# A change to a kernel

A Trainium2 kernel in raw Bass. Each change is traced through the code before it is run; then its result is given, and at the end why.

## The inputs

From the reference program:

~~~python
kernel_name = 'mk_gnn_ffn_d1_gnn_r8_ab80e1'
~~~

The reference program's inputs, by name, type and shape:

~~~text
x: float32 [12500, 256]
src: int32 [212500]
dst: int32 [212500]
edge_weight: float32 [212500]
L0_gnn_W: float32 [256, 256]
L0_gnn_b: float32 [256]
L0_ffn_Wr: float32 [256, 8]
L0_ffn_br: float32 [8]
L0_ffn_W1: float32 [8, 256, 256]
L0_ffn_b1: float32 [8, 256]
L0_ffn_g1: float32 [8, 256]
L0_ffn_be1: float32 [8, 256]
L0_ffn_m1: float32 [8, 256]
L0_ffn_v1: float32 [8, 256]
L0_ffn_W2: float32 [8, 256, 256]
L0_ffn_b2: float32 [8, 256]
L0_ffn_g2: float32 [8, 256]
L0_ffn_be2: float32 [8, 256]
L0_ffn_m2: float32 [8, 256]
L0_ffn_v2: float32 [8, 256]
L0_ffn_Wo: float32 [8, 256, 256]
L0_ffn_bo: float32 [8, 256]
~~~

## The kernel

This version passes the check below. Parts that the changes do not touch are left out, as marked.

~~~python
from contextlib import ExitStack
import concourse.bass as bass
from concourse import mybir
F32 = mybir.dt.float32
F32R = mybir.dt.float32r
I32 = mybir.dt.int32
ALU = mybir.AluOpType
ACT = mybir.ActivationFunctionType
AX_X = mybir.AxisListType.X
P = 128
D = 256
KT = D // P
E = 8
N = 12500
NE = 212500
NT = 125
TILES = N // NT
GT = 4
GN = GT * NT
G = TILES // GT
C = 18
WIN = C * P
PC = 3
PT = C // PC
PG = PT * GT
PS = PG // E
GR = 6
SR = 3
AHEAD = 2
LEAD = PG + PG // 2
ROWS = 125
COLS = NE // ROWS
SE = 125
SELF = -(-(N - NT + WIN) // P)
XN = 5
XC = N // NT // XN
XB = 8
LN_EPS = 1e-5
BN_EPS = 1e-3
NPAR = 5
def gnn_experts(nc, x, src, dst, edge_weight, W, b, Wr, br, W1, b1, g1, be1, m1, v1,
                W2, b2, g2, be2, m2, v2, Wo, bo, out):
    xn_table = nc.dram_tensor("xn_table", [N, D], F32).ap()
    sum_table = nc.dram_tensor("sum_table", [N + P, D], F32).ap()
    self_src = nc.dram_tensor("self_src", [NE], I32).ap()
    self_dst = nc.dram_tensor("self_dst", [NE], I32).ap()
    self_w = nc.dram_tensor("self_w", [NE], F32).ap()
    with ExitStack() as ctx:
        def sb(name, shape, dt=F32):
            return ctx.enter_context(nc.sbuf_tensor(name, shape, dt))
        def sem(name):
            return ctx.enter_context(nc.semaphore(name))
        with ExitStack() as early:
            xbuf = early.enter_context(nc.sbuf_tensor("xbuf", [P, XB, XN * D], F32))
            dstrows = early.enter_context(nc.sbuf_tensor("dstrows", [P, COLS], I32))
            below = early.enter_context(nc.sbuf_tensor("below", [P, COLS], F32))
            dst_all = early.enter_context(nc.sbuf_tensor("dst_all", [ROWS, COLS], I32))
            next_i = early.enter_context(nc.sbuf_tensor("next_i", [ROWS, 1], I32))
            start_row = early.enter_context(nc.sbuf_tensor("start_row", [1, 2, TILES + 1], F32))
            self_i = early.enter_context(nc.sbuf_tensor("self_i", [P, 2, SELF], I32))
            self_f = early.enter_context(nc.sbuf_tensor("self_f", [P, SELF], F32))
            part_i = early.enter_context(nc.sbuf_tensor("part_i", [P, 1], I32))
            edge_i = early.enter_context(nc.sbuf_tensor("edge_i", [SE, 3], I32))
            edge_w = early.enter_context(nc.sbuf_tensor("edge_w", [SE, 1], F32))
            dst_row = early.enter_context(nc.sbuf_tensor("dst_row", [SE, SE], I32))
            same = early.enter_context(nc.sbuf_tensor("same", [SE, 4, SE], F32))
            edge_f = early.enter_context(nc.sbuf_tensor("edge_f", [SE, 8], F32))
            node_i = early.enter_context(nc.sbuf_tensor("node_i", [P, NT], I32))
            thr_i = early.enter_context(nc.sbuf_tensor("thr_i", [P, TILES], I32))
            thrp_i = early.enter_context(nc.sbuf_tensor("thrp_i", [P, 1], I32))
            row_hit = early.enter_context(nc.sbuf_tensor("row_hit", [P, TILES], F32))
            bn_row = [early.enter_context(nc.sbuf_tensor(f"bn_row{n}", [NPAR * E * KT, P], F32)) for n in (1, 2)]
            bn_col = [early.enter_context(nc.sbuf_tensor(f"bn_col{n}", [P, NPAR * E * KT], F32)) for n in (1, 2)]
# ... lines 74 to 103 left out
        with ExitStack() as early:
            hot = early.enter_context(nc.sbuf_tensor("hot", [P, SR, PC, NT], F32))
# ... lines 106 to 122 left out
        with ExitStack() as early:
            b_row = early.enter_context(nc.sbuf_tensor("b_row", [1, D], F32))
            b_half = early.enter_context(nc.sbuf_tensor("b_half", [1, 2, D], F32R))
            bo_sb = early.enter_context(nc.sbuf_tensor("bo_sb", [E, D], F32))
            bo_half = early.enter_context(nc.sbuf_tensor("bo_half", [E, 2, D], F32R))
# ... lines 128 to 132 left out
        def ps(name):
            return ctx.enter_context(nc.psum_tensor(name, [P, 512], F32))
# ... lines 135 to 138 left out
        ps_mix = ps("ps_mix")
# ... lines 140 to 175 left out
        s_aggn = sem("agg_copied")
# ... lines 177 to 192 left out
        s_bo = sem("bo_product_done")
        s_boy = sem("bo_added")
        s_l1 = sem("layer1_done")
        s_h1 = sem("h1_hi_done")
# ... lines 197 to 201 left out
        s_y = sem("y_added")
        s_out = sem("y_stored")
        BODY_STEPS = 16
# ... lines 205 to 219 left out
        FULL, NO_SECOND, LAST = (True, True, True), (True, False, True), (False, False, False)
        def has_pieces(parts, s):
            return parts[0] if s < E // 2 else parts[1]
        def gathered_count(g, r):
            return 16 * PC * (PG // GR) * g + 16 * PC * (r // GR + 1)
        def split_count(g, s, u):
            return PS * (E * g + s) + u + 1
# ... lines 227 to 232 left out
            def load_x(c):
                if c >= XB:
                    sp.wait_ge(s_xout[c % XB], 16 * (c // XB))
                sp.dma_start(xbuf[0:NT, c % XB, :], x_v[:, c * XN * D:(c + 1) * XN * D]).then_inc(s_xin[c % XB], 16)
# ... lines 237 to 252 left out
            def load_lists(start, i, lists):
                for to, of in zip((idx, win_dst, win_w), lists):
                    sp.dma_start(to[:, i, :], of[bass.ds(start, WIN)].rearrange("(p c) -> p c", c=C)
                                 ).then_inc(s_win[i], 16)
            def start_of(tile):
                return sp.value_load(starts[0:1, bass.ds(tile, 1)], min_val=0, max_val=NE - WIN)
# ... lines 259 to 279 left out
                def load_edges(first):
                    edges = bass.ds(first, SE)
                    for to, of in ((edge_i[:, 0:1], src), (edge_i[:, 1:2], dst), (edge_w[:], edge_weight)):
                        sp.dma_start(to, of[edges].rearrange("(p o) -> p o", o=1)).then_inc(s_gin, 16)
                    sp.dma_start(dst_row[:], dst[edges].unsqueeze(0).broadcast_to([SE, SE])).then_inc(s_gin, 16)
# ... lines 285 to 295 left out
            def load_window(tile, i):
                start = start_of(tile)
                with sp.If(general_sp > 0):
                    load_lists(start, i, (self_src, self_dst, self_w))
                with sp.Else():
                    load_lists(start, i, (src, dst, edge_weight))
# ... lines 302 to 314 left out
            def load_x1(g):
                sp.dma_start(x1[:], x_t[bass.ds(g, 1)].rearrange("o p t d -> (o p) t d")).then_inc(s_x1in, 16)
# ... lines 317 to 320 left out
            def store_y(g):
                sp.wait_ge(s_y, GT * E * g + GT * E)
                sp.dma_start(out_t[bass.ds(g, 1)].rearrange("o p t d -> (o p) t d"), y).then_inc(s_out, 16)
            def body(g, parts, first=False):
                for s in range(0, E, 2):
                    if s == 2 and not first:
                        store_y(g - 1)
                    if parts == FULL:
                        tile = 2 + AHEAD + s // 2
                        sp.wait_ge(s_piece, PT * GT * g + PT * (tile + 1))
                        load_window(GT * g + GT + tile, tile % GT)
                    if parts[2] and s == 2:
                        sp.wait_ge(s_y, GT * E * g + GT)
                        load_x1(g + 1)
# ... lines 335 to 412 left out
            def deviations(n, half, wanted):
                act.wait_ge(s_var, wanted)
                nc.scalar.activation(small[0:NT, half, 3, 0:n], small[0:NT, half, 2, 0:n], ACT.Sqrt,
                                     bias=eps[0:NT, 0:1]).then_inc(s_dev, 1)
# ... lines 417 to 437 left out
            def weights_hi(n):
                act.wait_ge(s_wraw[n % 2], 16 * (n // 2 + 1))
                if n == 0:
                    nc.scalar.copy(gw_hi[:].rearrange("p k d -> p (k d)"), nat[:, 0, 0:KT * D]).then_inc(s_whi, 1)
                    return
                layer, pair = divmod(n - 1, 4)
                nc.scalar.copy(w_hi[layer][:, 2 * pair:2 * pair + 2].rearrange("p e k d -> p (e k d)"),
                               nat[:, n % 2, :]).then_inc(s_whi, 1)
            def copy_agg(tile, i):
                act.wait_ge(s_piece, PT * tile + PT)
                nc.scalar.copy(agg[:, i, :], ps_agg[0:NT, i % 2 * D:(i % 2 + 1) * D]).then_inc(s_aggn, 1)
            def rows_hi_of(q, r, gathered):
                i, u = r // PT % GT, r % PT
                act.wait_ge(s_gath[r % GR], gathered)
                act.wait_ge(s_piece, q - SR + 1)
                for c in range(PC):
                    k = u * PC + c
                    last = nc.scalar.activation(rows_hi[:, r % SR, c, :], gath[:, r % GR, c, :], ACT.Copy,
                                                scale=win_w[:, i, k:k + 1])
                last.then_inc(s_rhi, 1)
            def slot_rows_hi(g, s, us=range(PS)):
                for u in us:
                    r = LEAD + PS * s + u
                    rows_hi_of(PG * g + r, r, gathered_count(g, r))
            def split_hi(g, done, hi, out_sem, k):
                act.wait_ge(done, KT * g + k + 1)
                nc.scalar.copy(hi[:, k, :], ps_mix[:, 0:GN]).then_inc(out_sem, 1)
# ... lines 465 to 498 left out
                def copy_done(s):
                    if has_pieces(parts, s) and s % 2 == 1:
                        i = (s // 2 + 2) % GT
                        if i == 0:
                            act.wait_ge(s_ta, KT * g + 2 * KT)
                        copy_agg(GT * g + GT + 2 + s // 2, i)
# ... lines 505 to 510 left out
                    def rows(n):
                        for of, u in now[:n]:
                            slot_rows_hi(g, of, [u])
                        del now[:n]
# ... lines 515 to 546 left out
        def _(dve):
            steps = [0]
            def setup(ins):
                ins.then_inc(s_setup, 1)
                steps[0] += 1
                dve.wait_ge(s_setup, steps[0])
# ... lines 553 to 564 left out
            def layer_norm_stats(n, half, src_of, link):
                for m in range(n):
                    last = v.bn_stats(stat[0:NT, m, :], src_of(m))
                link(last)
                st = stat[0:NT, 0:n, :]
                sm = [small[0:NT, half, q, 0:n] for q in range(4)]
                v.tensor_tensor(sm[0], st[:, :, 1], st[:, :, 4], ALU.add)
                v.tensor_tensor(sm[1], st[:, :, 1], st[:, :, 4], ALU.subtract)
                link(v.tensor_tensor(sm[2], st[:, :, 2], st[:, :, 5], ALU.add))
                link(v.scalar_tensor_tensor(sm[3], sm[1], 0.25, sm[1], ALU.mult, ALU.mult))
                return v.scalar_tensor_tensor(sm[2], sm[2], 1.0 / D, sm[3], ALU.mult, ALU.add)
            def layer_norm_affine(n, half, j, link):
                sm = [small[0:NT, half, q, 0:n] for q in range(4)]
                link(v.reciprocal(affine[0:NT, 0, j:j + n], sm[3]))
                return v.scalar_tensor_tensor(affine[0:NT, 1, j:j + n], sm[0], -0.5, affine[0:NT, 0, j:j + n],
                                              ALU.mult, ALU.mult)
# ... lines 581 to 643 left out
                dve.wait_ge(s_starts, 1)
                v.tensor_copy(starts[:], thr_i[0:1, :]).then_inc(s_gstarts, 1)
                v.tensor_copy(edge_f[:, 0:1], part_i[0:SE, :]).then_inc(s_gstep, 1)
                dve.wait_ge(s_gstep, 1)
                v.tensor_scalar(same[:, 0, :], node_f[0:SE, 0:SE], edge_f[:, 0:1], None, ALU.is_lt)
                v.tensor_scalar(edge_f[:, 1:2], edge_f[:, 0:1], float(N), None, ALU.add).then_inc(s_gstep, 1)
                dve.wait_ge(s_gstep, 2)
                with dve.Fori(0, NE // SE) as c:
                    done = [0]
                    def glink(ins):
                        ins.then_inc(s_gloop, 1)
                        done[0] += 1
                        dve.wait_ge(s_gloop, c * 6 + done[0])
                    dve.wait_ge(s_gin, c * 64 + 64)
                    glink(v.tensor_copy(edge_f[:, 2:3], edge_i[:, 1:2]))
                    glink(v.tensor_scalar(same[:, 1, :], dst_row[:], edge_f[:, 2:3], None, ALU.is_equal))
                    v.tensor_scalar(same[:, 2, :], dst_row[:], edge_f[:, 2:3], edge_w[:], ALU.is_equal, ALU.mult)
                    glink(v.tensor_tensor(same[:, 3, :], same[:, 1, :], same[:, 0, :], ALU.mult))
                    glink(v.tensor_reduce(edge_f[:, 3:4], same[:, 3, :], AX_X, ALU.max))
                    glink(v.tensor_tensor(edge_f[:, 4:5], edge_f[:, 1:2], edge_f[:, 2:3], ALU.subtract))
                    glink(v.tensor_tensor(edge_f[:, 5:6], edge_f[:, 4:5], edge_f[:, 3:4], ALU.mult))
                    v.tensor_tensor(edge_i[:, 2:3], edge_f[:, 5:6], edge_f[:, 2:3], ALU.add).then_inc(s_gsame, 1)
                    dve.wait_ge(s_gmm, c + 1)
                    v.tensor_copy(gath[0:SE, 1, 0, :], ps_mix[0:SE, 0:D]).then_inc(s_gsum, 1)
                    assert done[0] == 6
            def stage(g, tile, i):
                dve.wait_ge(s_win[i], 48 * g + 48)
                return v.tensor_scalar(rel[:, i, :], win_dst[:, i, :], thr_f[:, bass.ds(tile, 1)], None, ALU.subtract)
            def onehot_weighted(q, r):
                i, u = r // PT % GT, r % PT
                dve.wait_ge(s_piece, q - SR + 1) if not (isinstance(q, int) and q < SR) else None
                for c in range(PC):
                    k = u * PC + c
                    last = v.tensor_scalar(hot[:, r % SR, c, :], node_f[:], rel[:, i, k:k + 1],
                                           win_w[:, i, k:k + 1], ALU.is_equal, ALU.mult)
                last.then_inc(s_hot, 1)
            def onehot_of_split(q, r):
                i, u = r // PT % GT, r % PT
                dve.wait_ge(s_piece, q - SR + 1)
                v.tensor_tensor(hot_r[:, r % SR, :, :], node_f[:].unsqueeze(1).broadcast_to([P, PC, NT]),
                                rel[:, i, u * PC:(u + 1) * PC].unsqueeze(2).broadcast_to([P, PC, NT]),
                                ALU.is_equal).then_inc(s_hot, 1)
            def rows_lo_of(r, c, split):
                i, k = r // PT % GT, r % PT * PC + c
                if c == 0:
                    dve.wait_ge(s_rhi, split)
                last = v.scalar_tensor_tensor(rows_lo[:, r % SR, c, :], gath[:, r % GR, c, :],
                                              win_w[:, i, k:k + 1], rows_hi[:, r % SR, c, :].bitcast(F32),
                                              ALU.mult, ALU.subtract)
                if c == PC - 1:
                    last.then_inc(s_rlo, 1)
            def slot_steps(g, s):
                steps = [(onehot_of_split, (PG * g + LEAD + PS * s + u, LEAD + PS * s + u)) for u in range(PS)]
                return steps + [(rows_lo_of, (LEAD + PS * s + u, c, split_count(g, s, u)))
                                for u in range(PS) for c in range(PC)]
            def run(steps, count):
                for step, args in steps[:count]:
                    step(*args)
                del steps[:count]
            def lo_half(lo, whole, hi, lo_done):
                v.tensor_tensor(lo, whole, hi.bitcast(F32), ALU.subtract).then_inc(lo_done, 1)
            def add_x1(g, i):
                dve.wait_ge(s_wp, 2 * g + i + 1)
                v.tensor_tensor(x1[:, 2 * i:2 * i + 2, :], ps_mix[0:NT, :].rearrange("p (t d) -> p t d", t=2),
                                x1[:, 2 * i:2 * i + 2, :], ALU.add).then_inc(s_x1, 1)
            def norm(g):
                if not (isinstance(g, int) and g == 0):
                    dve.wait_ge(s_t2, KT * g)
                for i in range(GT):
                    last = v.tensor_scalar(xn2[:, i, :], x1[:, i, :], affine[0:NT, 0, i:i + 1],
                                           affine[0:NT, 1, i:i + 1], ALU.mult, ALU.add)
                last.then_inc(s_xn2, 1)
            weights_left = list(range(13))
            def split_weights():
                n = weights_left.pop(0)
                dve.wait_ge(s_whi, n + 1)
                if n == 0:
                    lo_half(gw_lo[:].rearrange("p k d -> p (k d)"), nat[:, 0, 0:KT * D],
                            gw_hi[:].rearrange("p k d -> p (k d)"), s_wlo)
                    return
                layer, pair = divmod(n - 1, 4)
                lo_half(w_lo[layer][:, 2 * pair:2 * pair + 2].rearrange("p e k d -> p (e k d)"), nat[:, n % 2, :],
                        w_hi[layer][:, 2 * pair:2 * pair + 2].rearrange("p e k d -> p (e k d)"), s_wlo)
            def pieces(tiles):
                for tile in tiles:
                    setup(stage(tile // GT, tile, tile % GT))
                    for u in range(PT):
                        onehot_weighted(tile * PT + u, tile * PT + u)
                        if weights_left and u < 3:
                            split_weights()
            pieces(range(GT))
            for k in range(KT):
                dve.wait_ge(s_tahi, k + 1)
                lo_half(agg_lo[:, k, :], ps_mix[:, 0:GN], agg_hi[:, k, :], s_talo)
            pieces(range(GT, GT + 1))
            dve.wait_ge(s_x1in, 16)
            for i in range(2):
                add_x1(0, i)
            dve.wait_ge(s_x1, 2)
            layer_norm_stats(GT, 0, lambda m: x1[:, m, :], setup).then_inc(s_var, 1)
            dve.wait_ge(s_dev, XC + 1)
            setup(layer_norm_affine(GT, 0, 0, setup))
            norm(0)
            pieces(range(GT + 1, GT + 2))
            setup(stage(1, GT + 2, 2))
            for k in range(KT):
                dve.wait_ge(s_x2hi, k + 1)
                lo_half(x2_lo[:, k, :], ps_mix[:, 0:GN], x2_hi[:, k, :], s_x2lo)
            run(slot_steps(0, 0), PS + PS * PC)
            def add_y(g, e, half, first=False):
                if e == 0 and half == 0 and not first:
                    dve.wait_ge(s_out, 16 * g)
                dve.wait_ge(s_l3, GT * (E * g + e) + 2 * half + 2)
                for i in range(2 * half, 2 * half + 2):
                    into = x1[:, i, :] if e == 0 else y[:, i, :]
                    v.scalar_tensor_tensor(y[:, i, :], ps_y[half][0:NT, i % 2 * D:(i % 2 + 1) * D],
                                           probs[:, i, e:e + 1], into, ALU.mult, ALU.add).then_inc(s_y, 1)
            def body(g, parts, base, first=False):
                done = [0]
                def link(ins):
                    ins.then_inc(s_step, 1)
                    done[0] += 1
                    dve.wait_ge(s_step, base + done[0])
                def link_after(ins, other_steps, count):
                    ins.then_inc(s_step, 1)
                    done[0] += 1
                    run(other_steps, count)
                    dve.wait_ge(s_step, base + done[0])
                def hidden_lo(s, layer, k):
                    hi, lo, hi_done, lo_done = ((h1_hi, h1_lo, s_h1, s_h1lo), (h2_hi, h2_lo, s_h2, s_h2lo))[layer]
                    dve.wait_ge(hi_done, KT * (E * g + s) + k + 1)
                    lo_half(lo[:, k, :], h_full[:, k, :], hi[:, k, :], lo_done)
                def softmax_shift():
                    dve.wait_ge(s_lg, g + 1)
                    if not first:
                        dve.wait_ge(s_y, GT * E * g)
                    halves = ps_mix[0:NT, 0:GT * 2 * E].rearrange("p (t h e) -> p t h e", h=2, e=E)
                    bias = br_all[:].unsqueeze(1).broadcast_to([NT, GT, E])
                    link(v.tensor_tensor(probs[:], halves[:, :, 0, :], bias, ALU.add))
                    link(v.tensor_tensor(probs[:], halves[:, :, 1, :], probs[:], ALU.add))
                    link(v.tensor_reduce(psmall[:, 0, :], probs[:], AX_X, ALU.max))
                    v.tensor_tensor(probs[:], probs[:], psmall[:, 0, :].unsqueeze(2).broadcast_to([NT, GT, E]),
                                    ALU.subtract).then_inc(s_lgs, 1)
                def softmax_sums(steps):
                    dve.wait_ge(s_exp, g + 1)
                    link_after(v.tensor_reduce(psmall[:, 1, :], probs[:], AX_X, ALU.add), steps, 1)
                    link_after(v.reciprocal(psmall[:, 1, :], psmall[:, 1, :]), steps, 1)
                def softmax_scale():
                    link(v.tensor_tensor(probs[:], probs[:], psmall[:, 1, :].unsqueeze(2).broadcast_to([NT, GT, E]),
                                         ALU.mult))
                    link(v.tensor_copy(probs_hi[:], probs[:]))
                    v.tensor_copy(probs_three[:, :, 0, :], probs_hi[:].bitcast(F32))
                    v.tensor_copy(probs_three[:, :, 2, :], probs_hi[:].bitcast(F32))
                    v.tensor_tensor(probs_three[:, :, 1, :], probs[:], probs_hi[:].bitcast(F32),
                                    ALU.subtract).then_inc(s_prob, 1)
                def add_bo(i):
                    dve.wait_ge(s_bo, 2 * g + i + 1)
                    dve.wait_ge(s_y, GT * E * g + (i + 1) * GT)
                    v.tensor_tensor(y[:, 2 * i:2 * i + 2, :], ps_mix[0:NT, :].rearrange("p (t d) -> p t d", t=2),
                                    y[:, 2 * i:2 * i + 2, :], ALU.add).then_inc(s_boy, 1)
                def sum_steps(s):
                    if not (parts == FULL if s == E else has_pieces(parts, s)):
                        return []
                    if s % 2 == 0:
                        tile = 2 + s // 2
                        link(stage(g + 1 + tile // GT, GT * g + GT + tile, tile % GT))
                    return slot_steps(g, s)
                def lo_of_agg(k):
                    dve.wait_ge(s_tahi, KT * g + KT + k + 1)
                    lo_half(agg_lo[:, k, :], ps_mix[:, 0:GN], agg_hi[:, k, :], s_talo)
                def lo_of_x2(k):
                    dve.wait_ge(s_x2hi, KT * g + KT + k + 1)
                    lo_half(x2_lo[:, k, :], ps_mix[:, 0:GN], x2_hi[:, k, :], s_x2lo)
                steps = []
                for s in range(E):
                    steps += sum_steps(s + 1) if s < E - 1 else []
                    hidden_lo(s, 0, 0)
                    if 0 < s < E - 1:
                        run(steps, 1)
                    hidden_lo(s, 0, 1)
                    if s == 0:
                        if not first:
                            for half in range(2):
                                add_y(g - 1, E - 1, half)
                        run(steps, PS)
                        softmax_shift()
                    if parts[2] and s == 6:
                        dve.wait_ge(s_dev, g + XC + 2)
                        link_after(layer_norm_affine(GT, 0, 0, lambda ins: link_after(ins, steps, 1)), steps, 1)
                        norm(g + 1)
                    if parts[2] and s == 7:
                        lo_of_x2(0)
                    if s == 2:
                        add_bo(0)
                        dve.wait_ge(s_boy, 2 * g + 1)
                    if 0 < s < E - 1:
                        run(steps, max(len(steps) - PS * PC, 0))
                    if parts[2] and s == 4:
                        lo_of_agg(0)
                    run(steps, 0 if s == E - 2 else 2 * PC if s == E - 1 else PC)
                    if parts[2] and s == 5:
                        dve.wait_ge(s_x1in, 16 * g + 32)
                        add_x1(g + 1, 0)
                    if s > 0:
                        add_y(g, s - 1, 0, first)
                    if s < E - 2:
                        run(steps, PC)
                    if s == E - 2:
                        hidden_lo(s, 1, 0)
                    if s > 0:
                        add_y(g, s - 1, 1)
                    if s == 2:
                        add_bo(1)
                        dve.wait_ge(s_boy, 2 * g + 2)
                    if parts[2] and s == 4:
                        lo_of_agg(1)
                    if parts[2] and s == 5:
                        add_x1(g + 1, 1)
                    if parts[2] and s == 7:
                        lo_of_x2(1)
                    if s == E - 1:
                        steps = sum_steps(E)
                        run(steps, PS)
                    if s == 0:
                        softmax_sums(steps)
                    if s == 1:
                        run(steps, 1)
                    if s != E - 2:
                        hidden_lo(s, 1, 0)
                        run(steps, PC if s == 2 else 2)
                    hidden_lo(s, 1, 1)
                    run(steps, PC if s == E - 2 else PS * PC)
                    if s == 0:
                        softmax_scale()
                    if parts[2] and s == 5:
                        dve.wait_ge(s_x1, 2 * g + 4)
                        layer_norm_stats(GT, 0, lambda m: x1[:, m, :], link).then_inc(s_var, 1)
                if parts == FULL:
                    assert done[0] == BODY_STEPS, done
                return done[0]
            body(0, FULL, 0, first=True)
            with dve.Fori(1, G - 2) as g:
                body(g, FULL, g * BODY_STEPS)
            n = body(G - 2, NO_SECOND, (G - 2) * BODY_STEPS)
            body(G - 1, LAST, (G - 2) * BODY_STEPS + n)
            for half in range(2):
                add_y(G - 1, E - 1, half)
        @block.tensor
        def _(pe):
            mm = nc.tensor.matmul
            pe.wait_ge(s_hit, 1)
            mm(ps_mix[0:TILES, 0:1], row_hit[0:ROWS, :], ones[0:ROWS, 0:1], start=True, stop=True).then_inc(s_rows, 1)
            pe.wait_ge(s_start, 1)
            mm(ps_mix[0:1, 0:TILES], find[0:TILES, 5:6], ident[0:TILES, 0:TILES], start=True, stop=True)
            mm(ps_mix[0:1, P:P + TILES], find[0:TILES, 4:5], ident[0:TILES, 0:TILES], start=True, stop=True)
            mm(ps_mix[0:1, 2 * P:2 * P + 1], find[0:ROWS, 8:9], ones[0:ROWS, 0:1],
               start=True, stop=True).then_inc(s_start_t, 1)
            n_small = 2 * NPAR + 4
            pe.wait_ge(s_small, 16 * n_small)
            pe.wait_ge(s_starts, 1)
            rows = NPAR * E * KT
            for n in range(2):
                last = mm(ps_mix[:, n * D:n * D + rows], bn_row[n][:], ident[0:rows, 0:rows], start=True, stop=True)
            last.then_inc(s_bnt, 1)
            pe.wait_ge(s_bn, 1)
            pe.wait_ge(s_flag, 1)
            general_pe = pe.value_load(general[0:1, 0:1], min_val=0, max_val=1)
            with pe.If(general_pe > 0):
                with pe.Fori(0, NE // SE) as c:
                    pe.wait_ge(s_grow, c * 16 + 16)
                    pe.wait_ge(s_gsame, c + 1)
                    mm(ps_mix[0:SE, 0:D], same[:, 2, :], gath[0:SE, 0, 0, :], start=True, stop=True).then_inc(s_gmm, 1)
            def product(out, hi_l, lo_l, hi_r, lo_r, start=True, stop=True):
                mm(out, hi_l, hi_r, start=start, stop=False)
                mm(out, hi_l, lo_r, start=False, stop=False)
                return mm(out, lo_l, hi_r, start=False, stop=stop)
            def sum_piece(q, r, gathered, split=None):
                tile, u = r // PT, r % PT
                o = ps_agg[0:NT, tile % 2 * D:(tile % 2 + 1) * D]
                pe.wait_ge(s_hot, q + 1)
                if split is None:
                    pe.wait_ge(s_gath[r % GR], gathered)
                    for c in range(PC):
                        last = mm(o, hot[:, r % SR, c, :], gath[:, r % GR, c, :],
                                  start=(u == 0 and c == 0), stop=(u == PT - 1 and c == PC - 1))
                else:
                    pe.wait_ge(s_rhi, split)
                    for c in range(PC):
                        mm(o, hot_r[:, r % SR, c, :], rows_hi[:, r % SR, c, :],
                           start=(u == 0 and c == 0), stop=False)
                    pe.wait_ge(s_rlo, split)
                    for c in range(PC):
                        last = mm(o, hot_r[:, r % SR, c, :], rows_lo[:, r % SR, c, :],
                                  start=False, stop=(u == PT - 1 and c == PC - 1))
                last.then_inc(s_piece, 1)
            def transpose_block(src_of, k, done):
                for i in range(GT):
                    last = nc.tensor.transpose(ps_mix[:, i * NT:(i + 1) * NT], src_of[:, i, k * P:(k + 1) * P],
                                               ident[0:NT, 0:NT])
                last.then_inc(done, 1)
            def w_product(i):
                for t in range(2):
                    tile = slice((2 * i + t) * NT, (2 * i + t + 1) * NT)
                    o = ps_mix[0:NT, t * D:(t + 1) * D]
                    mm(o, ones_r[:], b_pair[:], start=True, stop=False)
                    for k in range(KT):
                        last = product(o, agg_hi[:, k, tile], agg_lo[:, k, tile], gw_hi[:, k, :], gw_lo[:, k, :],
                                       start=False, stop=k == KT - 1)
                last.then_inc(s_wp, 1)
            for r in range(PG):
                if r >= PT and r % PT == 0:
                    pe.wait_ge(s_aggn, r // PT)
                sum_piece(r, r, gathered_count(0, r))
            pe.wait_ge(s_aggn, GT)
            transpose_block(agg, 0, s_ta)
            pe.wait_ge(s_talo, 1)
            transpose_block(agg, 1, s_ta)
            for r in range(PG, PG + PT):
                sum_piece(r, r, gathered_count(0, r))
            pe.wait_ge(s_talo, 2)
            pe.wait_ge(s_wlo, 1)
            pe.wait_ge(s_stacked, 16 * 5)
            w_product(0)
            pe.wait_ge(s_x1, 1)
            w_product(1)
            pe.wait_ge(s_aggn, GT + 1)
            for r in range(PG + PT, LEAD):
                sum_piece(r, r, gathered_count(0, r))
            pe.wait_ge(s_xn2, 1)
            transpose_block(xn2, 0, s_t2)
            pe.wait_ge(s_x2lo, 1)
            transpose_block(xn2, 1, s_t2)
            pe.wait_ge(s_wlo, 13)
            def output(g, e, first=False):
                for i in range(GT):
                    if i % 2 == 0 and not (first and e == 0):
                        pe.wait_ge(s_y, GT * (E * g + e) + i - 2)
                    o = ps_y[i // 2][0:NT, i % 2 * D:(i % 2 + 1) * D]
                    tile = slice(i * NT, (i + 1) * NT)
                    for k in range(KT):
                        if i == 0:
                            pe.wait_ge(s_h2, KT * (E * g + e) + k + 1)
                        mm(o, h2_hi[:, k, tile], w_hi[2][:, e, k, :], start=k == 0, stop=False)
                        mm(o, h2_hi[:, k, tile], w_lo[2][:, e, k, :], start=False, stop=False)
                        if i == 0:
                            pe.wait_ge(s_h2lo, KT * (E * g + e) + k + 1)
                        last = mm(o, h2_lo[:, k, tile], w_hi[2][:, e, k, :], start=False, stop=k == KT - 1)
                    last.then_inc(s_l3, 1)
            def body(g, parts, first=False):
                def layer(s, n):
                    ps_o, hi, lo, done = ((ps_h1, x2_hi, x2_lo, s_l1), (ps_h2, h1_hi, h1_lo, s_l2))[n]
                    if n == 0 and s == 0:
                        pe.wait_ge(s_x2lo, KT * g + KT)
                    if n == 1:
                        pe.wait_ge(s_h1lo, KT * (E * g + s) + KT)
                    if n == 0 and not (first and s == 0):
                        pe.wait_ge(s_h1, KT * (E * g + s))
                    if n == 1 and not (first and s == 0):
                        pe.wait_ge(s_h2, KT * (E * g + s))
                    for m in range(KT):
                        for k in range(KT):
                            cols = slice(m * P, (m + 1) * P)
                            last = product(ps_o[m][:, 0:GN], w_hi[n][:, s, k, cols], w_lo[n][:, s, k, cols],
                                           hi[:, k, :], lo[:, k, :], start=k == 0, stop=k == KT - 1)
                        last.then_inc(done, 1)
                def sums(s):
                    if has_pieces(parts, s):
                        if s % 2 == 0:
                            pe.wait_ge(s_aggn, GT * g + GT + s // 2 + 2)
                        for u in range(PS):
                            r = LEAD + PS * s + u
                            sum_piece(PG * g + r, r, gathered_count(g, r), split_count(g, s, u))
                def logits():
                    for i in range(GT):
                        o = ps_mix[0:NT, i * 2 * E:(i + 1) * 2 * E]
                        tile = slice(i * NT, (i + 1) * NT)
                        for k in range(KT):
                            pair = wr_pair[:, k, :, :].rearrange("p h e -> p (h e)")
                            mm(o, x2_hi[:, k, tile], pair, start=k == 0, stop=False)
                            last = mm(o, x2_lo[:, k, tile], pair, start=False, stop=k == KT - 1)
                    last.then_inc(s_lg, 1)
                def bo_product(i):
                    for t in range(2):
                        last = mm(ps_mix[0:NT, t * D:(t + 1) * D], probs_t[:, 2 * i + t, :], bo_three[:],
                                  start=True, stop=True)
                    last.then_inc(s_bo, 1)
                for s in range(E):
                    layer(s, 0)
                    if s == 0 and not first:
                        output(g - 1, E - 1)
                    if s < E - 1:
                        sums(s)
                    if s == 0:
                        logits()
                    if s == 2:
                        pe.wait_ge(s_pts, g + 1)
                        bo_product(0)
                    if parts[2] and s == 4:
                        pe.wait_ge(s_aggn, GT * g + 2 * GT)
                        transpose_block(agg, 0, s_ta)
                    if parts[2] and s == 5:
                        pe.wait_ge(s_talo, KT * g + 2 * KT)
                        w_product(0)
                    if parts[2] and s == 7:
                        pe.wait_ge(s_xn2, g + 2)
                        transpose_block(xn2, 0, s_t2)
                    if s > 0:
                        output(g, s - 1, first)
                    if s == 1:
                        pe.wait_ge(s_prob, g + 1)
                        for i in range(GT):
                            last = nc.tensor.transpose(ps_mix[0:3 * E, i * NT:(i + 1) * NT],
                                                       probs_three[:, i, :, :].rearrange("p h e -> p (h e)"),
                                                       ident[0:NT, 0:NT])
                        last.then_inc(s_pt, 1)
                    if s == 2:
                        pe.wait_ge(s_boy, 2 * g + 1)
                        bo_product(1)
                    if parts[2] and s == 4:
                        pe.wait_ge(s_talo, KT * g + KT + 1)
                        transpose_block(agg, 1, s_ta)
                    if parts[2] and s == 5:
                        pe.wait_ge(s_x1, 2 * g + 3)
                        w_product(1)
                    if parts[2] and s == 7:
                        pe.wait_ge(s_x2lo, KT * g + KT + 1)
                        transpose_block(xn2, 1, s_t2)
                    if s == E - 1:
                        sums(s)
                    layer(s, 1)
            body(0, FULL, first=True)
            with pe.Fori(1, G - 2) as g:
                body(g, FULL)
            body(G - 2, NO_SECOND)
            body(G - 1, LAST)
            output(G - 1, E - 1)
_INS = ["x", "src", "dst", "edge_weight", "L0_gnn_W", "L0_gnn_b", "L0_ffn_Wr", "L0_ffn_br", "L0_ffn_W1", "L0_ffn_b1",
        "L0_ffn_g1", "L0_ffn_be1", "L0_ffn_m1", "L0_ffn_v1", "L0_ffn_W2", "L0_ffn_b2", "L0_ffn_g2", "L0_ffn_be2",
        "L0_ffn_m2", "L0_ffn_v2", "L0_ffn_Wo", "L0_ffn_bo"]
def kernel(**inputs):
    import numpy as _np
    import concourse.bacc as _bacc
    from concourse import mybir as _mybir
    from concourse.bass_utils import run_bass_kernel_spmd as _run
    nc = _bacc.Bacc("TRN2", target_bir_lowering=False, num_devices=1)
    arrays, args = {}, []
    for name in _INS:
        a = _np.ascontiguousarray(inputs[name])
        arrays[f"in_{name}"] = a
        args.append(nc.dram_tensor(f"in_{name}", a.shape, _mybir.dt.from_np(a.dtype), kind="ExternalInput").ap())
    args.append(nc.dram_tensor("out_x", (N, D), F32, kind="ExternalOutput").ap())
    gnn_experts(nc, *args)
    r = _run(nc, [arrays], core_ids=[0])
    return r.results[0]["out_x"]
~~~

## The check

Each version is built for the chip and then run in the instruction-level simulator with its race detector on. The run must end, and the outputs must be finite and agree with the reference within bounds. A version can fail by a data race, a semaphore race, a deadlock, NaN or inf, wrong values, a read of memory that it has not written, or a refusal by the build. The simulator fills memory that was never written with NaN and refuses most reads of bytes that still belong to an earlier tile. The race detector takes semaphore waits and drains, with what follows from them, as order. Queue order serves between TensorE's matmuls and transposes, except in the row-tile case below; on another engine it does not order a compute instruction's write after an earlier compute instruction's read, whatever the distance. It also counts as data races, when nothing orders them, two engines on one PSUM bank and 32-partition quadrant, reads included; two matmuls from different row tiles of one tiling mode into one bank and quadrant; and two Pool instructions in which different Q7 cores both read or both write the same 16 partitions, the cores being counted from each operand's start partition. A wait on an engine's compute instruction covers its earlier compute instructions. Most reads of SBUF or PSUM bytes last written under another tensor's name are refused, padding included.

## Change 1, to the kernel above

~~~diff
--- before.py
+++ after.py
@@ -841,6 +841,9 @@
                     if parts[2] and s == 4:
                         lo_of_agg(0)
                     run(steps, 0 if s == E - 2 else 2 * PC if s == E - 1 else PC)
+                    if s == 3:
+                        add_bo(1)
+                        dve.wait_ge(s_boy, 2 * g + 2)
                     if parts[2] and s == 5:
                         dve.wait_ge(s_x1in, 16 * g + 32)
                         add_x1(g + 1, 0)
@@ -852,9 +855,6 @@
                         hidden_lo(s, 1, 0)
                     if s > 0:
                         add_y(g, s - 1, 1)
-                    if s == 2:
-                        add_bo(1)
-                        dve.wait_ge(s_boy, 2 * g + 2)
                     if parts[2] and s == 4:
                         lo_of_agg(1)
                     if parts[2] and s == 5:
@@ -1040,6 +1040,7 @@
                         bo_product(0)
                     if parts[2] and s == 4:
                         pe.wait_ge(s_aggn, GT * g + 2 * GT)
+                        pe.wait_ge(s_boy, 2 * g + 2)
                         transpose_block(agg, 0, s_ta)
                     if parts[2] and s == 5:
                         pe.wait_ge(s_talo, KT * g + 2 * KT)
~~~

### Trace

1. The hunks, in order.
 - DVE `body`, s == 3: adds `add_bo(1)` and `dve.wait_ge(s_boy, 2 * g + 2)` after `run(steps, ... else PC)` and before `add_y(g, 2, 0)`. Touches `ps_mix[0:NT, :]`, `y[:, 2:4, :]`, `s_bo`, `s_y`, `s_boy`.
 - DVE `body`, s == 2: removes the same pair, which stood after `add_y(g, 1, 1)`.
 - PE `body`, s == 4 under `parts[2]`: adds `pe.wait_ge(s_boy, 2 * g + 2)` before `transpose_block(agg, 0, s_ta)`, which writes `ps_mix`.

2. Do the waits inside the moved `add_bo(1)` have the right values? It waits `s_bo >= 2g+2` and `s_y >= GT*E*g + 2*GT = 32g+8`. Each `add_y` half adds 2 to `s_y`. Before s = 3, `add_y(g,0,*)` ran at s = 1 and `add_y(g,1,*)` at s = 2, giving exactly 32g+8. For g = 0 that is 8; for g = 10, 328; for g = 24, 776. So DVE waits only for its own already issued work, and `add_y(g,1,1)`'s write of `y[:, 2:4]` is ordered before the new read of it.

3. Can `s_bo` reach 2g+2? PE at s = 2 issues `bo_product(0)`, `output(g, 1)`, waits `s_boy >= 2g+1`, then issues `bo_product(1)` and `layer(2, 1)`. The 2g+1 comes from `add_bo(0)` at DVE s = 2, which stays with its wait. DVE reaches s = 3 only after `hidden_lo(2, 1, 1)`, which needs `s_h2`, hence `layer(2, 1)`, issued on PE after `bo_product(1)`. The wait is met without any PE work from s = 3 on.

4. Could the new PE wait close a cycle? At s = 4 PE wants 2g+2 from DVE s = 3. Before it, DVE runs `hidden_lo(3,0,*)`, which depends on PE `layer(3,0)`; the one-hots of slot 4, whose `s_piece >= q - 2` reaches at most slot 3, that is PE `sums(3)`; and three `rows_lo_of` steps waiting `s_rhi`. All the PE work named comes before PE s = 4. The ACT body is partly left out, but the rows of slot 4 wait on `s_piece` and gathers, as printed in `rows_hi_of`. In FULL, `sums(4)` just before the new wait already needs `s_rlo` for slot 4, whose remaining steps follow `add_bo(1)` on DVE. In NO_SECOND, `sum_steps(4)` is empty and DVE needs only `layer(3,0)` and its activation. No cycle appears.

5. `ps_mix` now stays occupied longer: who else touches its bank between `bo_product(1)` and the later read? PE s = 2 tail and s = 3 issue `layer`, `sums` and `output`, writing `ps_h1`, `ps_h2`, `ps_agg`, `ps_y`. The next `ps_mix` writer is `transpose_block(agg, 0, s_ta)` at s = 4, and `pe.wait_ge(s_boy, 2 * g + 2)` stands before it. The printed `split_hi` reads `ps_mix` only after that transpose's `s_ta`. The PSUM page of the Trainium skill makes two engines in one bank and quadrant a collision, so this wait carries the change, NO_SECOND in particular.

6. LAST has `parts[2]` false, so the PE wait is absent; is a writer left open? It has no transposes or `w_product` at s = 4 to 7, and only `output(G - 1, E - 1)` follows, into `ps_y`. No later `ps_mix` write exists. For other g, the next logits follow all of s = 4 to 7.

7. Is `y` ordered afterwards? `add_y(g, 2, 0)` touches `y[:, 0:2]`; `add_y(g, 2, 1)` reads `y[:, 2:4]` after `dve.wait_ge(s_boy, 2 * g + 2)`. The bias still enters each half once. `store_y` waits `s_y >= 32g+32`, reached by increments after that wait.

8. Did the s = 2 removal strip an order needed by its neighbours? `hidden_lo(2, 1, 0)` overwrites `h2_lo`, read by `output(g, 1)`; `add_y(g,1,1)` waits `s_l3 >= 4*(8g+1)+4`, all of that output. PE's s = 3 `output(g, 2)` waits `s_y` at 32g+6 and 32g+8 itself. `rel` rewritten at s = 3 was last read a whole window ago, with many DVE self-waits between.

9. Counts: `add_bo` uses no `link`, so `done[0]` stays 16. `s_boy` is incremented only on DVE, each followed by its own wait, so no threshold can be met by a different increment.

10. Forecast: nothing found. The riskiest access is the s = 4 transpose into `ps_mix` against the delayed read, closed by `pe.wait_ge(s_boy, 2 * g + 2)`. A pass is expected.

Verdict before the run: it passes the check (chance of passing: 95 in 100).

### Result

The version passed the check.

## Why change 1 passed

A near version failed with a data race:

~~~text
PsumBankConflict: PSUM bank conflict (core 0): PE WRITE(ps_mix) and the earlier DVE READ(ps_mix) both use PSUM bank 7, partitions 0-31, and nothing orders them: the earlier instruction is DVE instruction #5070 and engine PE is only synchronized with DVE instructions through #5069.
Prior Instruction I-4952 : DVE TensorTensor wait:S[y_added]>=744 out=[dt.float32@nat_set+512:[[4096, 125], [1, 512]]] in=[dt.float32@ps_mix_set:[[512, 125], [1, 512]], dt.float32@nat_set+512:[[4096, 125], [1, 512]]] op=AluOpType.add  update:S[bo_added]++1
[cut]
~~~

From that version to this one:

~~~diff
--- before.py
+++ after.py
@@ -1041,4 +1041,5 @@
                     if parts[2] and s == 4:
                         pe.wait_ge(s_aggn, GT * g + 2 * GT)
+                        pe.wait_ge(s_boy, 2 * g + 2)
                         transpose_block(agg, 0, s_ta)
                     if parts[2] and s == 5:
~~~

Moving `add_bo(1)` from s == 2 to s == 3 lets its read of `ps_mix` last until PE's next write there, `transpose_block(agg, 0, s_ta)` at s == 4. The added `pe.wait_ge(s_boy, 2 * g + 2)` orders the two. Without it the near version failed: the named DVE add waits `S[y_added]>=744`, which is 32·23 + 8, so g = 23 = `G - 2`, the `NO_SECOND` body.

There `sums(4)` issues nothing, so PE has no `s_rlo` wait for slot 4 before the transpose. Its latest DVE wait before the transpose is likely `s_h1lo` in `layer(3, 1)`, met by `hidden_lo(3, 0, 1)`, just before the moved add; this fits "only synchronized with DVE instructions through #5069", one short of #5070. In `FULL` bodies, `sums(4)` waits for `rows_lo_of` steps issued after the add, which covers it.

In the passing kernel the add preceded `hidden_lo(2, 1, 0)`, and `output(g, 2)` waits for its `s_h2lo`, so the transpose was already ordered.

The rule, no two engines unordered on one PSUM bank and quadrant, is in the message and in the Trainium skill's PSUM page. The new wait closes no cycle: the add's own waits need `bo_product(1)` and the `add_y` halves of s = 1 and 2, all fed by PE work issued earlier, and the DVE work ahead of the add needs no PE work from s = 4 on (step 4).

On a chip. No chip run of this version is shown, and a pass in the simulator leaves that open.

The trace in hindsight. The forecast was right. Step 5 decided it: it names the delayed read, the s = 4 transpose and the closing wait, and singles out `NO_SECOND`, which the near run confirms with g = 23. Step 4 gives the reason `FULL` is covered (`s_rlo` of slot 4) and shows there is no cycle; the pass settles the deadlock doubt. The values in steps 2, 7 and 8 recount correctly: 8, 328, 776, 32g+6, 32g+8, 32g+32. Step 4 leans partly on the left-out ACT body, and step 5 uses the printed `split_hi` without its unseen callers.

To carry over. When a PSUM read moves later on one engine, check the next writer of that bank in every variant of the body: a wait that covers it in the full body can be absent where a variant skips the work carrying that wait.
